# A change to a kernel

A Trainium2 kernel in Tile for eight cores. Each change is traced through the code before it is run; then its result is given, and at the end why.

## The inputs

From the reference program:

~~~python
kernel_name = 'mk_prb_d1_jaxref_r8_bfec6f'
_drawn_inputs = setup_float32
def setup_float32(seed: int=0):
    np.random.seed(seed)
    _w = jnp.asarray
    def _L0_attn_setup():
        import jax, jax.numpy as jnp
        import numpy as np
        HEAD_NUM = 16
        NEG_BIG = 1000000.0
        key = jax.random.key(0)
        ks = jax.random.split(key, 5)
        E = 128
        B, S = (1, 512)
        x = jax.random.normal(ks[0], (B, S, E), dtype=jnp.float32)
        W1 = jax.random.normal(ks[1], (E, 3 * E), dtype=jnp.float32) * (1.0 / np.sqrt(E))
        b1 = jax.random.normal(ks[2], (3 * E,), dtype=jnp.float32) * 0.02
        Wp = jax.random.normal(ks[3], (E, E), dtype=jnp.float32) * (1.0 / np.sqrt(E))
        bp = jax.random.normal(ks[4], (E,), dtype=jnp.float32) * 0.02
        return {'x': x, 'W1': W1, 'b1': b1, 'Wp': Wp, 'bp': bp}
    _L0_attn_in = _L0_attn_setup()
    def _L0_ffn_setup():
        import jax, jax.numpy as jnp
        import numpy as np
        TOP_K = 2
        def _ffn(x, gw, uw, dw):
            return jax.nn.silu(x @ gw.T) * (x @ uw.T) @ dw.T
        key = jax.random.key(0)
        ks = jax.random.split(key, 8)
        w = lambda k, shape: jax.random.normal(k, shape, jnp.float32) * 0.02
        return dict(x=jax.random.normal(ks[0], (4, 256, 128), jnp.float32), gate_w=w(ks[1], (8, 128)), expert_gate=w(ks[2], (8, 352, 128)), expert_up=w(ks[3], (8, 352, 128)), expert_down=w(ks[4], (8, 128, 352)), shared_gate=w(ks[5], (352, 128)), shared_up=w(ks[6], (352, 128)), shared_down=w(ks[7], (128, 352)))
    _L0_ffn_in = _L0_ffn_setup()
    _d = {'L0_attn_x': _L0_attn_in['x'], 'L0_attn_W1': _L0_attn_in['W1'], 'L0_attn_b1': _L0_attn_in['b1'], 'L0_attn_Wp': _L0_attn_in['Wp'], 'L0_attn_bp': _L0_attn_in['bp'], 'L0_ffn_gate_w': _L0_ffn_in['gate_w'], 'L0_ffn_expert_gate': _L0_ffn_in['expert_gate'], 'L0_ffn_expert_up': _L0_ffn_in['expert_up'], 'L0_ffn_expert_down': _L0_ffn_in['expert_down'], 'L0_ffn_shared_gate': _L0_ffn_in['shared_gate'], 'L0_ffn_shared_up': _L0_ffn_in['shared_up'], 'L0_ffn_shared_down': _L0_ffn_in['shared_down']}
    _x0 = _d['L0_attn_x']
    _d['L0_attn_x'] = jax.random.normal(jax.random.fold_in(jax.random.key(0), 1), (8, 512, 128), dtype=_x0.dtype)
    del _x0
    return _d
def setup_float32(seed=0):
    import zlib
    import numpy as np
    out = dict(_drawn_inputs(seed))
    spreads = {}
    factors = {'L0_attn_b1': 17.328,
     'L0_attn_bp': 15.961,
     'L0_ffn_gate_w': 8.0,
     'L0_ffn_expert_gate': 8.0,
     'L0_ffn_expert_up': 8.0,
     'L0_ffn_expert_down': 8.0,
     'L0_ffn_shared_gate': 5.959,
     'L0_ffn_shared_up': 5.908,
     'L0_ffn_shared_down': 5.937}
    for name, (base, spread) in spreads.items():
        noise = np.random.default_rng([zlib.crc32(name.encode()), seed]).standard_normal(out[name].shape)
        drawn = base * np.exp(spread * noise) if base else spread * noise
        out[name] = jnp.asarray(drawn.astype(out[name].dtype))
    for name, factor in factors.items():
        out[name] = (out[name] * factor).astype(out[name].dtype)
    return out
def setup_inputs():
    return {k: jnp.asarray(v).astype(jnp.bfloat16) for k, v in setup_float32(0).items()}
~~~

## The kernel

This version passes the check below.

~~~python
import numpy as np
from contextlib import ExitStack
from concourse import bass, mybir
from concourse.libnrt import (
    PhysicalAddress,
    TRN2_NUM_CORES_PER_NODE,
    get_dma_mask_from_physical,
    logical_to_physical_core_id,
)
from concourse.kernels.custom_comms.operand import DstId, remote_transfer
BF = mybir.dt.bfloat16
F32 = mybir.dt.float32
U32 = mybir.dt.uint32
ACTF = mybir.ActivationFunctionType
ALU = mybir.AluOpType
AX = mybir.AxisListType
ET = mybir.EngineType
NODE = TRN2_NUM_CORES_PER_NODE
SAFE = 60.0
PBUFS = 8
QKLEAD = 400
ORDER = []
def input_shard_spec():
    return {"L0_attn_x": (("core_a", "core_b", "hbm"), None, None)}
def _phys_of(node_id_4):
    return [logical_to_physical_core_id(l, node_id_4, trn_type="TRN2") for l in range(NODE)]
def slow_attention(nc, tc, pool, bad, qT, kT, v1, aS):
    V, G = nc.vector, nc.gpsimd
    qD = nc.dram_tensor("slow_qD", [128, 512], BF)
    kD = nc.dram_tensor("slow_kD", [128, 512], BF)
    vD = nc.dram_tensor("slow_vD", [16, 512, 8], BF)
    big = pool.tile([128, 16384], F32, name="slow_big")
    kvw = pool.tile([128, 8192], BF, name="slow_kvw")
    qn = pool.tile([128, 4, 8], BF, name="slow_qn")
    S = pool.tile([128, 4, 512], F32, name="slow_S")
    m = pool.tile([128, 4], F32, name="slow_m")
    o = pool.tile([128, 4, 8], F32, name="slow_o")
    e = pool.tile([128, 1], F32, name="slow_e")
    kB = kvw[:, 0:4096].rearrange("p (d k) -> p k d", d=8).unsqueeze(1).to_broadcast([128, 4, 512, 8])
    vB = kvw[:, 4096:8192].rearrange("p (k d) -> p d k", d=8).unsqueeze(1).to_broadcast([128, 4, 8, 512])
    rv = nc.values_load(bad[0:1, 0:1], engines=[ET.DVE, ET.Pool], min_val=0, max_val=1,
                        skip_runtime_bounds_check_because="the flag is the 0/1 result of a comparison and only branched on")
    with tc.If(rv != 0):
        V.memset(e[:], float(np.e))
        G.dma_start(out=qD[:, :], in_=qT[:])
        G.dma_start(out=kD[:, :], in_=kT[:])
        for b in range(4):
            G.dma_start(out=vD[:, 128 * b:128 * b + 128, :].rearrange("h p d -> p h d"), in_=v1[:, b, :, 0:8])
        for h in range(16):
            for s in range(4):
                G.dma_start(out=qn[:, s, :], in_=qD[8 * h:8 * h + 8, 128 * s:128 * s + 128].rearrange("d p -> p d"))
            G.dma_start(out=kvw[:, 0:4096], in_=kD[8 * h:8 * h + 8, :].rearrange("d k -> (d k)").partition_broadcast(128))
            G.dma_start(out=kvw[:, 4096:8192], in_=vD[h].rearrange("k d -> (k d)").partition_broadcast(128))
            t = big[:].rearrange("p (s k d) -> p s k d", s=4, d=8)
            V.tensor_tensor(out=t, in0=qn[:].unsqueeze(2).to_broadcast([128, 4, 512, 8]), in1=kB, op=ALU.mult)
            V.tensor_reduce(out=S[:], in_=t, axis=AX.X, op=ALU.add)
            G.affine_select(out=S[:], in_=S[:], compare_op=ALU.is_ge, fill=-1.0e6, base=0,
                            pattern=[[128, 4], [-1, 512]], channel_multiplier=1)
            V.tensor_reduce(out=m[:], in_=S[:], axis=AX.X, op=ALU.max)
            V.tensor_tensor(out=S[:], in0=S[:], in1=m[:].unsqueeze(2).to_broadcast([128, 4, 512]), op=ALU.subtract)
            G.tensor_tensor(out=S[:].rearrange("p s k -> p (s k)"), in0=e[:].to_broadcast([128, 2048]),
                            in1=S[:].rearrange("p s k -> p (s k)"), op=ALU.pow)
            V.tensor_reduce(out=m[:], in_=S[:], axis=AX.X, op=ALU.add)
            t = big[:].rearrange("p (s d k) -> p s d k", s=4, d=8)
            V.tensor_tensor(out=t, in0=S[:].unsqueeze(2).to_broadcast([128, 4, 8, 512]), in1=vB, op=ALU.mult)
            V.tensor_reduce(out=o[:], in_=t, axis=AX.X, op=ALU.add)
            V.reciprocal(out=m[:], in_=m[:])
            V.tensor_tensor(out=aS[:, :, h, :], in0=o[:], in1=m[:].unsqueeze(2).to_broadcast([128, 4, 8]), op=ALU.mult)
def kernel(tc, ins, outs):
    with ExitStack() as ctx:
        _body(ctx, tc, ins, outs)
def _body(ctx, tc, ins, outs):
    nc = tc.nc
    out = outs[0]
    x_d = ins["L0_attn_x"]
    W1, b1, Wp, bp = ins["L0_attn_W1"], ins["L0_attn_b1"], ins["L0_attn_Wp"], ins["L0_attn_bp"]
    gate_w = ins["L0_ffn_gate_w"]
    eg, eu, ed = ins["L0_ffn_expert_gate"], ins["L0_ffn_expert_up"], ins["L0_ffn_expert_down"]
    sg, su, sd = ins["L0_ffn_shared_gate"], ins["L0_ffn_shared_up"], ins["L0_ffn_shared_down"]
    OFF = (0, 128, 224)
    cp = ctx.enter_context(tc.sbuf_pool(name="const", bufs=1))
    wk = ctx.enter_context(tc.sbuf_pool(name="work", bufs=1))
    sp = ctx.enter_context(tc.sbuf_pool(name="silu", bufs=25))
    pp = ctx.enter_context(tc.sbuf_pool(name="probs", bufs=PBUFS))
    psS = ctx.enter_context(tc.psum_pool(name="psS", bufs=4))
    psU = ctx.enter_context(tc.psum_pool(name="psU", bufs=2))
    psA = ctx.enter_context(tc.psum_pool(name="psA", bufs=1))
    psM = ctx.enter_context(tc.psum_pool(name="psM", bufs=1))
    ctx.enter_context(tc.manual_schedule(engines={ET.PE, ET.Activation, ET.DVE, ET.Pool, ET.SP}))
    mm = nc.tensor.matmul
    x = cp.tile([128, 4, 128], BF, name="x")
    xv = x_d[0].rearrange("(t p) f -> p t f", p=128)
    nc.sync.dma_start(out=x[:, 0:2, :], in_=xv[:, 0:2, :])
    nc.scalar.dma_start(out=x[:, 2:4, :], in_=xv[:, 2:4, :])
    gw_n = cp.tile([8, 128], BF, name="gw_n")
    nc.sync.dma_start(out=gw_n[:], in_=gate_w[:, :])
    def tload(name, dram2d):
        t = cp.tile([128, 1, dram2d.shape[0]], BF, name=name)
        nc.sync.dma_start_transpose(out=t[:], in_=dram2d)
        return t
    sgT = tload("sgT", sg[:, :])
    egf = eg.rearrange("e h f -> (e h) f")
    euf = eu.rearrange("e h f -> (e h) f")
    edf = ed.rearrange("e f h -> (e f) h")
    egT = [tload("egT0", egf[0:1408, :]), tload("egT1", egf[1408:2816, :])]
    suT = tload("suT", su[:, :])
    euT0 = tload("euT0", euf[0:1408, :])
    dT = [tload(f"edT{i}", edf[:, o:o + 128]) for i, o in enumerate(OFF)]
    euT = [euT0, cp.tile([128, 1, 1408], BF, name="euT1")]
    ident = cp.tile([128, 128], BF, name="ident")
    nc.gpsimd.memset(ident[:], 0.0)
    nc.gpsimd.affine_select(out=ident[:], in_=ident[:], compare_op=ALU.not_equal, fill=1.0, base=0,
                            pattern=[[-1, 128]], channel_multiplier=1)
    tri = cp.tile([128, 128], BF, name="tri")
    iota8 = cp.tile([128, 8], F32, name="iota8")
    nc.gpsimd.iota(iota8[:], pattern=[[1, 8]], base=0, channel_multiplier=0, allow_small_or_imprecise_dtypes=True)
    w1 = cp.tile([128, 384], BF, name="w1")
    nc.gpsimd.dma_start(out=w1[:], in_=W1[:, :])
    b1c = cp.tile([128, 3], BF, name="b1c")
    for k in range(3):
        nc.gpsimd.dma_start(out=b1c[:, k:k + 1], in_=b1[:].rearrange("(h k d o) -> k h d o", k=3, d=8, o=1)[k])
    maskc = nc.inline_tensor(
        np.array([[1.0 if (p // 8) % 4 == m else 0.0 for m in range(4)] +
                  [1.0 if p // 8 == h else 0.0 for h in range(16)] for p in range(128)], dtype=np.float32),
        name="maskc")
    mrow = cp.tile([128, 20], F32, name="mrow")
    nc.gpsimd.dma_start(out=mrow[:], in_=maskc[:, :])
    w1p = cp.tile([128, 3, 16, 8], BF, name="w1p")
    nc.gpsimd.tensor_copy(out=w1p[:].rearrange("p k h d -> p h k d"),
                          in_=w1[:].rearrange("p (h k d) -> p h k d", k=3, d=8))
    w1v = [w1p[:, k].rearrange("p h d -> p (h d)") for k in range(3)]
    sdn = cp.tile([128, 352], BF, name="sdn")
    nc.gpsimd.dma_start(out=sdn[:], in_=sd[:, :])
    wp = cp.tile([128, 128], BF, name="wp")
    nc.gpsimd.dma_start(out=wp[:], in_=Wp[:, :])
    bpb = cp.tile([128, 128], BF, name="bpb")
    nc.gpsimd.dma_start(out=bpb[:], in_=bp[:].partition_broadcast(128))
    xr = cp.tile([128, 2, 2, 128], BF, name="xr")
    nc.gpsimd.dma_start(out=xr[:], in_=x_d[0].rearrange("(h p e) f -> p h e f", p=128, e=2))
    b1f = wk.tile([128, 3], F32, name="b1f")
    nc.gpsimd.tensor_copy(out=b1f[:], in_=b1c[:])
    bqs = wk.tile([128, 1], F32, name="bqs")
    nc.gpsimd.tensor_scalar(out=bqs[:], in0=b1f[:, 0:1], scalar1=float(8 ** -0.5), scalar2=1.0, op0=ALU.mult,
                            op1=ALU.mult)
    onesq = cp.tile([128, 128], BF, name="onesq")
    nc.vector.memset(onesq[:], 1.0)
    v1 = cp.tile([128, 4, 16, 9], BF, name="v1")
    nc.vector.memset(v1[:], 1.0)
    eps = cp.tile([128, 1], F32, name="eps")
    nc.vector.memset(eps[:], 1e-5)
    warm = psS.tile([128, 512], F32, name="warm", tag="s")
    vflat = v1[:].rearrange("p b h d -> p (b h d)")[:, 0:512]
    def warmup(n):
        for k in range(n):
            mm(warm[:], onesq[:], vflat, start=True, stop=True)
    warmup(4)
    tp2 = psM.tile([128, 4 * 128 + 8], BF, name="tp2", tag="m")
    for t in range(4):
        nc.tensor.transpose(tp2[:, t * 128:(t + 1) * 128], x[:, t, :], ident[:])
    nc.tensor.transpose(tp2[:, 512:520], gw_n[:], ident[0:8, 0:8])
    st = wk.tile([128, 4, 6], F32, name="st")
    mv = wk.tile([128, 4, 2], F32, name="mv")
    std = wk.tile([128, 4], F32, name="std")
    rstd = wk.tile([128, 4], F32, name="rstd")
    xn = wk.tile([128, 4, 128], BF, name="xn")
    xnT = wk.tile([128, 512], BF, name="xnT")
    xT = wk.tile([128, 520], BF, name="xT")
    gwT = xT[:, 512:520]
    for hf in range(2):
        for t in (2 * hf, 2 * hf + 1):
            nc.vector.bn_stats(out=st[:, t, :], in_=x[:, t, :])
        for t in (2 * hf, 2 * hf + 1):
            nc.vector.bn_aggr(out=mv[:, t, :], in_=st[:, t, :])
        h2 = slice(2 * hf, 2 * hf + 2)
        nc.scalar.activation(out=std[:, h2], in_=mv[:, h2, 1], func=ACTF.Sqrt, bias=eps[:], scale=1.0)
        if hf == 0:
            nc.scalar.copy(out=xT[:], in_=tp2[:])
    warmup(2)
    tps = [psS.tile([128, 2, 128], BF, name=f"tp{h}", tag="s") for h in range(2)]
    for hf in range(2):
        h2 = slice(2 * hf, 2 * hf + 2)
        nc.vector.reciprocal(out=rstd[:, h2], in_=std[:, h2])
        for j in range(2):
            t = 2 * hf + j
            nc.vector.tensor_scalar(out=xn[:, t, :], in0=x[:, t, :], scalar1=mv[:, t, 0:1], scalar2=rstd[:, t:t + 1],
                              op0=ALU.subtract, op1=ALU.mult)
            nc.tensor.transpose(tps[hf][:, j, :], xn[:, t, :], ident[:])
        if hf == 0:
            warmup(1)
    for hf in range(2):
        nc.vector.tensor_copy(out=xnT[:, 256 * hf:256 * hf + 256], in_=tps[hf][:])
    acc = psA.tile([128, 4, 128], F32, name="acc")
    use_ring = ["s"]
    def bank(shape, dtype, name):
        r = use_ring[0]
        return (psS if r == "s" else psU).tile(shape, dtype, name=name, tag=r)
    def piece(p0, p1, e, o):
        if e == 0:
            return p0, p1, sgT[:, 0, o:o + p1 - p0], suT[:, 0, o:o + p1 - p0], e
        hh, c = (e - 1) // 4, 352 * ((e - 1) % 4) + o
        return p0, p1, egT[hh][:, 0, c:c + p1 - p0], euT[hh][:, 0, c:c + p1 - p0], e
    blocks = [([piece(0, 128, 0, o)], i, 0) for i, o in enumerate(OFF)]
    for hh in range(2):
        for e in range(4 * hh + 1, 4 * hh + 5):
            blocks += [([piece(0, 128, e, OFF[i])], i, e) for i in range(2)]
        for j in range(3):
            e = 4 * hh + 1 + j
            blocks.append(([piece(0, 32, 4 * hh + 4, 256 + 32 * j), piece(32, 64, e, 256), piece(64, 96, e, 288),
                            piece(96, 128, e, 320)], 2, e))
    NB = len(blocks)
    sil = [None] * NB
    sdT = cp.tile([128, 3, 128], BF, name="sdT")
    def gate(b):
        g = psS.tile([128, 512], F32, name="g", tag="s")
        for p0, p1, gw, _, _ in blocks[b][0]:
            mm(g[p0:p1], gw, xnT[:], start=True, stop=True, skip_group_check=True)
        s = sp.tile([128, 512], BF, name="s", tag="sil")
        nc.scalar.activation(out=s[:], in_=g[:], func=ACTF.Silu)
        sil[b] = s
    xe = [xnT] + [wk.tile([128, 512], BF, name=f"xe{e}") for e in range(8)]
    def up(b):
        s = sil[b]
        u = bank([128, 512], F32, name="u")
        for p0, p1, _, uw, e in blocks[b][0]:
            mm(u[p0:p1], uw, xe[e][:], start=True, stop=True, skip_group_check=True)
        nc.vector.tensor_tensor(out=s[:], in0=u[:], in1=s[:], op=ALU.mult)
    first = [True]
    def down(b):
        _, i, e = blocks[b]
        dw = sdT[:, i, :] if e == 0 else dT[i][:, 0, 128 * (e - 1):128 * e]
        hv = sil[b][:].rearrange("p (h q e) -> p h e q", h=2, e=2)
        for h in range(2):
            for par in range(2):
                mm(acc[:, 2 * h + par, :], hv[:, h, par, :], dw, start=first[0], stop=False, skip_group_check=True)
                first[0] = False
    def router():
        lps = psM.tile([128, 5, 8], F32, name="lps", tag="m")
        for t in range(4):
            mm(lps[:, t, :], xT[:, t * 128:(t + 1) * 128], gwT, start=(t == 0), stop=True, skip_group_check=True)
        mm(lps[:, 4, :], onesq[:], gwT, start=False, stop=True, skip_group_check=True)
        ls = wk.tile([128, 5, 8], F32, name="ls")
        nc.vector.tensor_copy(out=ls[:], in_=lps[:])
        t1 = wk.tile([128, 4, 8], F32, name="t1")
        nc.vector.tensor_tensor(out=t1[:], in0=ls[:, 4:5, :].to_broadcast([128, 4, 8]),
                                in1=mv[:, :, 0:1].to_broadcast([128, 4, 8]), op=ALU.mult)
        lg = wk.tile([128, 4, 8], F32, name="lg")
        nc.vector.tensor_tensor(out=lg[:], in0=ls[:, 0:4, :], in1=t1[:], op=ALU.subtract)
        mx = wk.tile([128, 4, 8], F32, name="mx")
        for t in range(4):
            nc.vector.max(out=mx[:, t, :], in_=lg[:, t, :])
        dl = wk.tile([128, 4], F32, name="dl")
        nc.vector.tensor_tensor(out=dl[:], in0=mx[:, :, 0], in1=mx[:, :, 1], op=ALU.subtract)
        ix = wk.tile([128, 4, 8], U32, name="ix")
        for t in range(4):
            nc.vector.max_index(out=ix[:, t, :], in_max=mx[:, t, :], in_values=lg[:, t, :])
        dls = wk.tile([128, 4], F32, name="dls")
        nc.vector.tensor_tensor(out=dls[:], in0=dl[:], in1=rstd[:], op=ALU.mult)
        th = wk.tile([128, 4], F32, name="th")
        ixf = wk.tile([128, 4, 2], F32, name="ixf")
        nc.vector.tensor_copy(out=ixf[:], in_=ix[:, :, 0:2])
        c1 = wk.tile([128, 4, 8], F32, name="c1")
        c2 = wk.tile([128, 4, 8], F32, name="c2")
        io = iota8[:].unsqueeze(1).to_broadcast([128, 4, 8])
        for k, c in ((0, c1), (1, c2)):
            nc.vector.tensor_tensor(out=c[:], in0=io, in1=ixf[:, :, k:k + 1].to_broadcast([128, 4, 8]),
                                    op=ALU.is_equal)
        def rest():
            nc.scalar.activation(out=th[:], in_=dls[:], func=ACTF.Tanh, scale=0.5)
            w12 = wk.tile([128, 2, 4], F32, name="w12")
            nc.vector.tensor_scalar(out=w12[:, 0, :], in0=th[:], scalar1=0.5, scalar2=0.5, op0=ALU.mult, op1=ALU.add)
            nc.vector.tensor_scalar(out=w12[:, 1, :], in0=th[:], scalar1=-0.5, scalar2=0.5, op0=ALU.mult, op1=ALU.add)
            for k, c in ((0, c1), (1, c2)):
                nc.vector.tensor_tensor(out=c[:], in0=c[:], in1=w12[:, k, :].unsqueeze(2).to_broadcast([128, 4, 8]),
                                        op=ALU.mult)
            comb = wk.tile([128, 4, 8], BF, name="comb")
            nc.vector.tensor_tensor(out=comb[:], in0=c1[:], in1=c2[:], op=ALU.add)
            return comb
        return rest
    st_ = {}
    def j_kv(which, dst, bias, scale):
        def f():
            ps = bank([128, 512], F32, name=f"ps{which}")
            mm(ps[:], w1v[which], xnT[:], start=True, stop=True)
            nc.vector.tensor_scalar(out=dst[:], in0=ps[:], scalar1=bias, scalar2=scale, op0=ALU.add, op1=ALU.mult)
        return f
    qT = wk.tile([128, 512], BF, name="qT")
    kT = wk.tile([128, 512], BF, name="kT")
    kz = [wk.tile([128, 512], BF, name=f"kz{m}") for m in range(4)]
    nc.gpsimd.memset(tri[:], 1.0)
    nc.gpsimd.affine_select(out=tri[:], in_=tri[:], compare_op=ALU.is_ge, fill=0.0, base=0,
                            pattern=[[1, 128]], channel_multiplier=-1)
    hsel = cp.tile([128, 16], BF, name="hsel")
    nc.gpsimd.tensor_copy(out=hsel[:], in_=mrow[:, 4:20])
    def j_k():
        j_kv(1, kT, b1f[:, 1:2], 1.0)()
        for m in range(4):
            nc.gpsimd.tensor_scalar(out=kz[m][:], in0=kT[:], scalar1=mrow[:, m:m + 1], scalar2=1.0, op0=ALU.mult,
                                    op1=ALU.mult)
    def j_v():
        vps = psM.tile([128, 4, 128], F32, name="vps", tag="m")
        for b in range(4):
            mm(vps[:, b, :], xnT[:, b * 128:(b + 1) * 128], w1v[2], start=(b == 0), stop=True, skip_group_check=True)
        nc.vector.tensor_copy(out=v1[:, :, :, 0:8], in_=vps[:].rearrange("p b (h d) -> p b h d", d=8))
    combB = wk.tile([128, 8, 512], BF, name="combB")
    xb = wk.tile([128, 4, 128], F32, name="xb")
    def j_comb():
        comb = st_["comb"]
        cps = bank([8, 512], BF, name="cps")
        for t in range(4):
            nc.tensor.transpose(cps[:, t * 128:(t + 1) * 128], comb[:, t, :], ident[:])
        combT = wk.tile([8, 512], BF, name="combT")
        nc.vector.tensor_copy(out=combT[:], in_=cps[:])
        combD = nc.dram_tensor("combD", [8, 512], BF)
        nc.sync.dma_start(out=combD[:, :], in_=combT[:])
        nc.sync.dma_start_transpose(out=euT[1][:], in_=euf[1408:2816, :])
        nc.sync.dma_start(out=combB[:, 2:5, :], in_=combD[2:5, :].partition_broadcast(128))
        nc.sync.dma_start(out=combB[:, 5:8, :], in_=combD[5:8, :].partition_broadcast(128))
        dv = dT[2][:, 0, :].rearrange("p (h e f) -> p h e f", h=2, e=4)
        for j in range(3):
            nc.gpsimd.tensor_copy(out=dv[0:32, :, j, :], in_=dv[32 + 32 * j:64 + 32 * j, :, 3, :])
        nc.gpsimd.tensor_tensor(out=xb[:], in0=xr[:].rearrange("p h e f -> p (h e) f"),
                                in1=bpb[:].unsqueeze(1).to_broadcast([128, 4, 128]), op=ALU.add)
        for e in range(3, 6):
            x_late(e)
    def x_late(e):
        eng = nc.gpsimd if e < 6 else nc.vector
        eng.tensor_tensor(out=xe[e][:], in0=combB[:, e - 1, :], in1=xnT[:], op=ALU.mult)
    def j_xe(e):
        def f():
            bps = bank([128, 512], F32, name="bps")
            for t in range(4):
                mm(bps[:, t * 128:(t + 1) * 128], st_["comb"][:, t, e - 1:e].to_broadcast([128, 128]), ident[:],
                   start=(t == 0), stop=True, skip_group_check=True)
            nc.vector.tensor_tensor(out=xe[e][:], in0=bps[:], in1=xnT[:], op=ALU.mult)
        return f
    def j_sd():
        sps = psM.tile([128, 3, 128], BF, name="sps", tag="m")
        for i, o in enumerate(OFF):
            nc.tensor.transpose(sps[:, i, :], sdn[:, o:o + 128], ident[:])
        nc.vector.tensor_copy(out=sdT[:], in_=sps[:])
        nc.vector.memset(sdT[0:32, 2, :], 0.0)
    qkm = wk.tile([128, 2], F32, name="qkm")
    bnd = wk.tile([128, 1], BF, name="bnd")
    def bound():
        for c, t in ((0, qT), (1, kT)):
            nc.vector.tensor_reduce(out=qkm[:, c:c + 1], in_=t[:], axis=AX.X, op=ALU.max, apply_absolute_value=True)
        nc.vector.tensor_tensor(out=bnd[:], in0=qkm[:, 0:1], in1=qkm[:, 1:2], op=ALU.mult)
    def j_q():
        j_kv(0, qT, b1f[:, 0:1], float(8 ** -0.5))()
    aS = wk.tile([128, 4, 16, 8], BF, name="aS")
    nc.gpsimd.memset(aS[:], 0.0)
    gath = [cp.tile([128, 8, 2, 128], BF, name=f"gath{i}") for i in range(3)]
    def j_guard():
        bdp = psM.tile([128, 16], F32, name="bdp", tag="m")
        mm(bdp[:], bnd[:].to_broadcast([128, 128]), hsel[:], start=True, stop=True)
        okh = wk.tile([128, 16], F32, name="okh")
        nc.vector.tensor_scalar(out=okh[:], in0=bdp[:], scalar1=SAFE, scalar2=None, op0=ALU.is_lt)
        okm = wk.tile([128, 1], F32, name="okm")
        nc.vector.tensor_reduce(out=okm[:], in_=okh[:], axis=AX.X, op=ALU.min)
        bad = wk.tile([128, 1], U32, name="bad")
        nc.vector.tensor_scalar(out=bad[:], in0=okm[:], scalar1=0.5, scalar2=None, op0=ALU.is_lt)
        slow_attention(nc, tc, wk, bad, qT, kT, v1, aS)
        st_["bad"] = bad
        st_["cc"] = ctx.enter_context(tc.collective(
            replica_groups=[list(range(8))], shared_outs=[g[:] for g in gath], sems=3))
    units = []
    for i in (1, 0, 2, 3):
        ent = [(m, b) for m in range(4) for b in range(i + 1)]
        for c in range(0, len(ent), 4):
            units.append((i, ent[c:c + 4], c + 4 >= len(ent)))
    U = len(units)
    Ps, avs = {}, {}
    def selects(n):
        i, ent, last = units[n]
        nd = sum(1 for m, b in ent if b == i)
        return [579] * 2 if i == 0 else [351] * 2 if i == 1 else [351] * nd
    def qk(n):
        i, ent, last = units[n]
        S = [psS.tile([128, 512], F32, name="S", tag="s") for j in range(4)]
        order = [(0, 0), (0, 1), (0, 2), (1, 0), (1, 1), (1, 2), (2, 0), (2, 1), (2, 2), (3, 0), (3, 1), (3, 2),
                 (0, 3), (1, 3), (2, 3), (3, 3)]
        for c, j in order:
                m, b = ent[c]
                mm(S[j][:, c * 128:(c + 1) * 128], kz[m][32 * j:32 * j + 32, b * 128:(b + 1) * 128],
                   qT[32 * j:32 * j + 32, i * 128:(i + 1) * 128], start=(c == 0), stop=True, skip_group_check=True)
        dg = [c for c, (m, b) in enumerate(ent) if b == i]
        for j in range(4):
            k = j % 2
            if k == 0:
                P = pp.tile([128, 2, 4, 128], BF, name="P", tag="P")
                Ps[n, j // 2] = P
            nc.scalar.activation(out=P[:, k].rearrange("p c q -> p (c q)"), in_=S[j][:], func=ACTF.Exp)
            if n == U - 1 and j >= 2:
                for c in dg:
                    nc.vector.tensor_tensor(out=P[:, k, c, :], in0=P[:, k, c, :], in1=tri[:], op=ALU.mult)
                continue
            if i <= 1:
                nc.gpsimd.affine_select(out=P[:, k, i::i + 1, :], in_=P[:, k, i::i + 1, :], compare_op=ALU.is_ge,
                                        fill=0.0, base=0, pattern=[[0, len(dg)], [1, 128]], channel_multiplier=-1)
            elif k == 1:
                for c in dg:
                    nc.gpsimd.affine_select(out=P[:, 0:2, c, :], in_=P[:, 0:2, c, :],
                                            compare_op=ALU.is_ge, fill=0.0, base=0, pattern=[[0, 2], [1, 128]],
                                            channel_multiplier=-1)
    osb = [wk.tile([128, 2, 128], BF, name=f"osb{h}") for h in range(3)]
    aT = [wk.tile([128, 256], BF, name=f"aT{h}") for h in range(2)]
    ats = {}
    def avu(n, h):
        i, ent, last = units[n]
        P = Ps[n, h]
        if i not in avs:
            avs[i] = [psM.tile([128, 16, 9], F32, name="av", tag="m"), True]
        av = avs[i][0]
        for k in range(2):
            j = 2 * h + k
            for c, (m, b) in enumerate(ent):
                mm(av[:, 4 * j + m, :], P[:, k, c, :], v1[:, b, 4 * j + m, :], start=avs[i][1], stop=True,
                   skip_group_check=True)
                avs[i][1] = False
        last = last and h == 1
        if last:
            rec = wk.tile([128, 16], F32, name=f"rec{i}")
            nc.vector.reciprocal(out=rec[:], in_=av[:, :, 8])
            a = wk.tile([128, 16, 8], BF, name=f"a{i}")
            nc.vector.tensor_tensor(out=a[:], in0=av[:, :, 0:8], in1=rec[:].unsqueeze(2).to_broadcast([128, 16, 8]),
                                    op=ALU.mult)
            nc.vector.copy_predicated(out=a[:].rearrange("p h d -> p (h d)"), mask=st_["bad"][:].to_broadcast([128, 128]),
                                      data=aS[:, i].rearrange("p h d -> p (h d)"))
            ats[i] = a
    def tr(i):
        atp = bank([128, 128], BF, name="atp")
        nc.tensor.transpose(atp[:], ats[i][:].rearrange("p h d -> p (h d)"), ident[:])
        nc.vector.tensor_scalar(out=aT[i // 2][:, (i % 2) * 128:(i % 2) * 128 + 128], in0=atp[:],
                                scalar1=b1f[:, 2:3], scalar2=None, op0=ALU.add)
    PIECE = ((0, 0, 128), (1, 0, 64), (1, 64, 128))
    def finish(k):
        hf, p0, p1 = PIECE[k]
        av_ = aT[hf][:].rearrange("p (q e) -> p e q", e=2)
        for par in range(2):
            mm(acc[p0:p1, 2 * hf + par, :], av_[:, par, p0:p1], wp[:], start=False, stop=True, skip_group_check=True)
        nc.vector.tensor_tensor(out=osb[k][p0:p1], in0=acc[p0:p1, 2 * hf:2 * hf + 2, :],
                                in1=xb[p0:p1, 2 * hf:2 * hf + 2, :], op=ALU.add)
    T = {"PE": 0, "ACT": 400, "DVE": 0, "POOL": 3000}
    LAT = 120
    done = {}
    ring = {"s": [0] * 4, "u": [0] * 2}
    rp = {"s": 0, "u": 0}
    psm = [0]
    INF = 1 << 40
    def at(*evs):
        return max([done.get(e, INF) for e in evs] + [0])
    def use(eng, ready, cost):
        T[eng] = max(T[eng], ready + LAT) + cost
        return T[eng]
    def slot_free(tag, n):
        r = ring[tag]
        return max([r[(rp[tag] + k) % len(r)] for k in range(n)] + [0])
    def take(free_at, tag=None):
        tag = tag or use_ring[0]
        ring[tag][rp[tag] % len(ring[tag])] = free_at
        rp[tag] += 1
    for k, v in dict(w0=0, w1=1530, su=2330, eu0=4230, ed0=5330, ed1=6730, eu1=9730).items():
        done[k] = v
    todo = {}
    def job(name, kind, deps, slots, cost, fn, post):
        todo[name] = (kind, deps, slots, cost, fn, post)
    def p_dve(ev, cost=600, slot=True):
        def post(t):
            r = use("DVE", t, cost)
            if slot:
                take(r)
            done[ev] = r
        return post
    def g_job(b):
        def post(t):
            r = use("ACT", t, 478)
            take(r, "s")
            done[f"sil{b}"] = r
        e = blocks[b][2]
        job(f"gate{b:02d}", "act", ["w1"] if e > 4 else ["w0"], 1, 264, lambda: gate(b), post)
    for b in range(NB):
        g_job(b)
    def p_router(t):
        done["onehot"] = use("DVE", t, 2100)
        st_["rest"] = st_["rest_"]
    def f_router():
        st_["rest_"] = router()
    job("a_router", "now", [], 0, 130, f_router, p_router)
    def f_comb0():
        st_["comb"] = st_["rest"]()
    def p_comb0(t):
        a = use("ACT", done["onehot"] - 500, 100)
        done["comb"] = use("DVE", a, 800)
    job("b_comb", "now", ["sil02"], 0, 0, f_comb0, p_comb0)
    def p_cps(t):
        r = use("DVE", t, 331)
        take(r)
        use("POOL", 7930, 900)
        done["ed2"] = T["POOL"]
        done["xb"] = use("POOL", 0, 1105)
        for e in range(3, 9):
            done[f"cB{e}"] = max(r + (5400 if e < 6 else 6600), 11130 if e < 6 else 12330)
            if e < 6:
                done[f"xe{e}"] = use("POOL", done[f"cB{e}"], 1105)
    job("c_comb", "dve0", ["comb"], 1, 264, j_comb, p_cps)
    def p_k(t):
        r = use("DVE", t, 600)
        take(r)
        done["kT"] = r
        for m in range(4):
            done[f"kz{m}"] = use("POOL", r, 659)
    job("d_k", "dve1", [], 1, 263, j_k, p_k)
    for e in (1, 2):
        job(f"e_xe{e}", "dve0", ["comb"], 1, 264, j_xe(e), p_dve(f"xe{e}"))
    def p_q(t):
        r = use("DVE", t, 600)
        take(r)
        done["qT"] = r
    job("f_q", "dve2", ["kT"], 1, 263, j_q, p_q)
    def p_m(ev, cost):
        def post(t):
            psm[0] = use("DVE", t, cost)
            done[ev] = psm[0]
        return post
    job("g_v", "m2", ["onehot"], 0, 264, j_v, p_m("v", 600))
    job("h_sd", "m1", ["onehot"], 0, 200, j_sd, p_m("sd", 350))
    def p_guard(t):
        r = use("DVE", t, 600)
        psm[0] = r - 400
        done["guard"] = max(use("DVE", r, 1350), use("POOL", r, 1500))
        use("POOL", 0, 1000)
        done["guard_"] = t
    for e in (6, 7, 8):
        job(f"e_xe{e}", "x", [f"cB{e}", f"mul{2 * e}"], 0, 0, lambda e=e: x_late(e),
            lambda t, e=e: done.__setitem__(f"xe{e}", use("DVE", t, 335)))
    job("i_bound", "x", ["qT", "kT", f"sil{NB - 3}"], 0, 0, bound,
        lambda t: done.__setitem__("bnd", use("DVE", done["qT"], 1500)))
    job("i_guard", "m3", ["bnd", "v", "sd", "xb"], 0, 30, j_guard, p_guard)
    def u_job(b):
        e = blocks[b][2]
        deps = [f"sil{b}", "su" if e == 0 else "eu0" if e < 5 else "eu1"] + \
            [f"xe{p[4]}" for p in blocks[b][0] if p[4]]
        job(f"up{b:02d}", "up", deps, 1, 266, lambda: up(b), p_dve(f"mul{b}"))
        job(f"down{b:02d}", "down", [f"mul{b}", "sd" if e == 0 else f"ed{blocks[b][1]}"], 0, 266, lambda: down(b),
            lambda t: done.__setitem__(f"down{b}", t))
    xe.append(None) if len(xe) < 9 else None
    for b in range(NB):
        u_job(b)
    def q_job(n):
        def post(t):
            sel = selects(n)
            b3 = ring["s"][(rp["s"] + 3) % 4]
            end3 = max(t, b3 + LAT) + 270
            if n == 0:
                T["ACT"] += 1283
            for j in range(4):
                r = use("ACT", t if j < 3 else end3, 478)
                take(r, "s")
                if n == U - 1 and j >= 2:
                    r = use("DVE", r, 130)
                elif units[n][0] <= 1:
                    r = use("POOL", r, sel[0])
                elif j % 2 == 1:
                    for c in sel:
                        r = use("POOL", r, c)
                done[f"p{2 * n + j // 2}"] = r
            done[f"qk{n}"] = T["PE"] = end3
        deps = ["qT"] + [f"kz{m}" for m in range(4)] + ([f"qk{n - 1}"] if n else [f"sil{b}" for b in range(NB)])
        if 2 * n + 1 >= PBUFS:
            deps.append(f"av{2 * n + 1 - PBUFS}")
        job(f"qk{n:02d}", "act", deps, 3, 350, lambda: qk(n), post)
        for h in range(2):
            a_job(n, h)
    def a_job(n, h):
        me = 2 * n + h
        def apost(t):
            done[f"av{me}"] = t
            if units[n][2] and h == 1:
                i = units[n][0]
                psm[0] = use("DVE", t, 1000)
                done[f"a{i}"] = psm[0]
        firsts[me] = h == 0 and (n == 0 or units[n - 1][2])
        job(f"av{me:02d}", "av", [f"p{me}", "v", "guard_"] + ([f"av{me - 1}"] if me else []), 0, 230,
            lambda: avu(n, h), apost)
    firsts = {}
    for n in range(U):
        q_job(n)
    for i in range(4):
        job(f"tr{i}", "tr", [f"a{i}"], 1, 70, lambda i=i: tr(i), p_dve(f"aT{i}", 190))
    for k, need in enumerate((("aT0", "aT1"), ("aT2",), ("aT3",))):
        job(f"zfin{k}", "fin", list(need) + [f"down{b}" for b in range(NB)], 0, 140,
            lambda k=k: finish(k), lambda t: use("DVE", t, 340))
    while todo:
        now = T["PE"]
        cand = []
        rings = {}
        gates_left = sum(1 for n in todo if n.startswith("gate")) > 3
        for name, (kind, deps, slots, cost, fn, post) in todo.items():
            if name == "b_comb":
                r = 0 if "sil2" in done else INF
            else:
                r = at(*deps) + (LAT if deps else 0)
            if kind[0] == "m" or (kind == "av" and firsts[int(name[2:])]):
                r = max(r, psm[0] + LAT)
            if slots:
                if kind == "act":
                    r = max(r, slot_free("s", slots) + LAT)
                    if slots == 3:
                        r = max(r, slot_free("s", 4) + LAT - QKLEAD)
                else:
                    if kind == "tr":
                        fs = INF
                    fs, fu = slot_free("s", slots), slot_free("u", slots)
                    if gates_left and fs < fu and fs <= now:
                        r = max(r, fs + LAT)
                        rings[name] = "s"
                    else:
                        r = max(r, fu + LAT)
                        rings[name] = "u"
            if r >= INF:
                continue
            s = max(now, r)
            aback, dback = T["ACT"] - s, T["DVE"] - s
            if s > now + 40:
                pr = 100 + (s - now) / 1000
            elif kind in ("now", "tr", "fin"):
                pr = 0
            elif kind == "act":
                pr = 1 if aback < 1300 else 33
            elif kind in ("dve0", "m1"):
                pr = 2 if dback < 700 else 30
            elif kind == "av":
                pr = 3
            elif kind in ("dve1", "dve2"):
                pr = 3 if dback < 700 else 30
            elif kind in ("m2", "m3"):
                pr = 4 if dback < 700 else 30
            elif kind == "x":
                pr = 4 if dback < 700 else 31
            elif kind == "up":
                pr = 5 if dback < 700 else 12 if dback < 1500 else 34
            else:
                pr = 10
            cand.append((pr, name, s))
        assert cand, (sorted(todo), done)
        pr, name, s = min(cand)
        kind, deps, slots, cost, fn, post = todo.pop(name)
        use_ring[0] = rings.get(name, "u")
        fn()
        T["PE"] = s + cost
        post(T["PE"])
        if ORDER is not None:
            ORDER.append((round(s), name, T["ACT"], T["DVE"], T["POOL"]))
    cc = st_["cc"]
    print('ORDER', *ORDER, sep='\n')
    ov = out.rearrange("r (h p e) f -> p r h e f", h=2, e=2)
    for arm in tc.SwitchCoreId([ET.Pool, ET.SP], n=2 * NODE):
        phys = _phys_of(arm.node_id_4 & 1)
        lg_ = arm.logical % NODE
        r = lg_ % 8
        root = phys[lg_ - r]
        if r == 0:
            inc = sum(bin(get_dma_mask_from_physical(phys[lg_ + k], root)).count("1") for k in range(1, 8))
            cc.wait_entry_barrier(synchronizes=[g[:] for g in gath])
            for k, (hf, p0, p1) in enumerate(PIECE):
                nc.sync.dma_start(out=ov[p0:p1, 0, hf], in_=osb[k][p0:p1])
                cc.wait_inc(cc.sems[k], inc, acquire=[gath[k][p0:p1]])
                nc.sync.dma_start(out=ov[p0:p1, 1:8, hf], in_=gath[k][p0:p1, 1:8])
        else:
            pa = PhysicalAddress.from_phys(root)
            for k, (hf, p0, p1) in enumerate(PIECE):
                cc.remote_dma_fused([remote_transfer(
                    dst_ids=[DstId(rid=pa.rid, pnc=pa.pnc)],
                    dma_engine_mask=get_dma_mask_from_physical(phys[lg_], root),
                    remote_sem=cc.sems[k].sem, src=osb[k][p0:p1], dst=gath[k][p0:p1, r])])
~~~

## The check

Each version is built for the chip and then run in the instruction-level simulator with its race detector on. The run must end, and the outputs must be finite and agree with the reference within bounds. A version can fail by a data race, a semaphore race, a deadlock, NaN or inf, wrong values, a read of memory that it has not written, or a refusal by the build. The simulator fills memory that was never written with NaN and refuses most reads of bytes that still belong to an earlier tile. Tile gives a tile its slot at its first write; tiles of one tag take their slots in the order in which the code first writes them, while other ready work may be reordered; a deadlock over slots is found when the kernel is built. The race detector takes semaphore waits and drains, with what follows from them, as order. Queue order serves between TensorE's matmuls and transposes, except in the row-tile case below; on another engine it does not order a compute instruction's write after an earlier compute instruction's read, whatever the distance. It also counts as data races, when nothing orders them, two engines on one PSUM bank and 32-partition quadrant, reads included; two matmuls from different row tiles of one tiling mode into one bank and quadrant; and two Pool instructions in which different Q7 cores both read or both write the same 16 partitions, the cores being counted from each operand's start partition. A wait on an engine's compute instruction covers its earlier compute instructions. Most reads of SBUF or PSUM bytes last written under another tensor's name are refused, padding included.

## Change 1, to the kernel above

~~~diff
--- before.py
+++ after.py
@@ -19,13 +19,13 @@
 SAFE = 60.0
 PBUFS = 8
 QKLEAD = 400
-ORDER = []
+ORDER = None
 def input_shard_spec():
     return {"L0_attn_x": (("core_a", "core_b", "hbm"), None, None)}
 def _phys_of(node_id_4):
     return [logical_to_physical_core_id(l, node_id_4, trn_type="TRN2") for l in range(NODE)]
 def slow_attention(nc, tc, pool, bad, qT, kT, v1, aS):
-    V, G = nc.vector, nc.gpsimd
+    G = nc.gpsimd
     qD = nc.dram_tensor("slow_qD", [128, 512], BF)
     kD = nc.dram_tensor("slow_kD", [128, 512], BF)
     vD = nc.dram_tensor("slow_vD", [16, 512, 8], BF)
@@ -36,12 +36,14 @@
     m = pool.tile([128, 4], F32, name="slow_m")
     o = pool.tile([128, 4, 8], F32, name="slow_o")
     e = pool.tile([128, 1], F32, name="slow_e")
+    neg1 = pool.tile([128, 1], F32, name="slow_neg1")
     kB = kvw[:, 0:4096].rearrange("p (d k) -> p k d", d=8).unsqueeze(1).to_broadcast([128, 4, 512, 8])
     vB = kvw[:, 4096:8192].rearrange("p (k d) -> p d k", d=8).unsqueeze(1).to_broadcast([128, 4, 8, 512])
-    rv = nc.values_load(bad[0:1, 0:1], engines=[ET.DVE, ET.Pool], min_val=0, max_val=1,
+    rv = nc.values_load(bad[0:1, 0:1], engines=[ET.Pool], min_val=0, max_val=1,
                         skip_runtime_bounds_check_because="the flag is the 0/1 result of a comparison and only branched on")
     with tc.If(rv != 0):
-        V.memset(e[:], float(np.e))
+        G.memset(e[:], float(np.e))
+        G.memset(neg1[:], -1.0)
         G.dma_start(out=qD[:, :], in_=qT[:])
         G.dma_start(out=kD[:, :], in_=kT[:])
         for b in range(4):
@@ -52,20 +54,38 @@
             G.dma_start(out=kvw[:, 0:4096], in_=kD[8 * h:8 * h + 8, :].rearrange("d k -> (d k)").partition_broadcast(128))
             G.dma_start(out=kvw[:, 4096:8192], in_=vD[h].rearrange("k d -> (k d)").partition_broadcast(128))
             t = big[:].rearrange("p (s k d) -> p s k d", s=4, d=8)
-            V.tensor_tensor(out=t, in0=qn[:].unsqueeze(2).to_broadcast([128, 4, 512, 8]), in1=kB, op=ALU.mult)
-            V.tensor_reduce(out=S[:], in_=t, axis=AX.X, op=ALU.add)
+            G.tensor_tensor(out=t, in0=qn[:].unsqueeze(2).to_broadcast([128, 4, 512, 8]), in1=kB, op=ALU.mult)
+            for w in (4, 2, 1):
+                G.tensor_tensor(out=t[:, :, :, 0:w], in0=t[:, :, :, 0:w], in1=t[:, :, :, w:2 * w], op=ALU.add)
+            G.tensor_copy(out=S[:], in_=t[:, :, :, 0])
             G.affine_select(out=S[:], in_=S[:], compare_op=ALU.is_ge, fill=-1.0e6, base=0,
                             pattern=[[128, 4], [-1, 512]], channel_multiplier=1)
-            V.tensor_reduce(out=m[:], in_=S[:], axis=AX.X, op=ALU.max)
-            V.tensor_tensor(out=S[:], in0=S[:], in1=m[:].unsqueeze(2).to_broadcast([128, 4, 512]), op=ALU.subtract)
+            r = big[:, 0:2048].rearrange("p (s k) -> p s k", s=4)
+            y = big[:, 2048:3072].rearrange("p (s k) -> p s k", s=4)
+            def fold(src, is_max):
+                w = 256
+                while w:
+                    lo, hi = src[:, :, 0:w], src[:, :, w:2 * w]
+                    if is_max:
+                        G.tensor_tensor(out=y[:, :, 0:w], in0=hi, in1=lo, op=ALU.subtract)
+                        G.tensor_scalar(out=y[:, :, 0:w], in0=y[:, :, 0:w], scalar1=0.0, scalar2=None, op0=ALU.max)
+                        hi = y[:, :, 0:w]
+                    G.tensor_tensor(out=r[:, :, 0:w], in0=lo, in1=hi, op=ALU.add)
+                    src, w = r, w // 2
+            fold(S[:], True)
+            G.tensor_tensor(out=S[:], in0=S[:], in1=r[:, :, 0:1].to_broadcast([128, 4, 512]), op=ALU.subtract)
             G.tensor_tensor(out=S[:].rearrange("p s k -> p (s k)"), in0=e[:].to_broadcast([128, 2048]),
                             in1=S[:].rearrange("p s k -> p (s k)"), op=ALU.pow)
-            V.tensor_reduce(out=m[:], in_=S[:], axis=AX.X, op=ALU.add)
+            fold(S[:], False)
+            G.tensor_tensor(out=m[:], in0=r[:, :, 0], in1=neg1[:].to_broadcast([128, 4]), op=ALU.pow)
             t = big[:].rearrange("p (s d k) -> p s d k", s=4, d=8)
-            V.tensor_tensor(out=t, in0=S[:].unsqueeze(2).to_broadcast([128, 4, 8, 512]), in1=vB, op=ALU.mult)
-            V.tensor_reduce(out=o[:], in_=t, axis=AX.X, op=ALU.add)
-            V.reciprocal(out=m[:], in_=m[:])
-            V.tensor_tensor(out=aS[:, :, h, :], in0=o[:], in1=m[:].unsqueeze(2).to_broadcast([128, 4, 8]), op=ALU.mult)
+            G.tensor_tensor(out=t, in0=S[:].unsqueeze(2).to_broadcast([128, 4, 8, 512]), in1=vB, op=ALU.mult)
+            w = 256
+            while w:
+                G.tensor_tensor(out=t[:, :, :, 0:w], in0=t[:, :, :, 0:w], in1=t[:, :, :, w:2 * w], op=ALU.add)
+                w //= 2
+            G.tensor_copy(out=o[:], in_=t[:, :, :, 0])
+            G.tensor_tensor(out=aS[:, :, h, :], in0=o[:], in1=m[:].unsqueeze(2).to_broadcast([128, 4, 8]), op=ALU.mult)
 def kernel(tc, ins, outs):
     with ExitStack() as ctx:
         _body(ctx, tc, ins, outs)
@@ -527,7 +547,7 @@
     def p_guard(t):
         r = use("DVE", t, 600)
         psm[0] = r - 400
-        done["guard"] = max(use("DVE", r, 1350), use("POOL", r, 1500))
+        done["guard"] = use("POOL", r, 1500)
         use("POOL", 0, 1000)
         done["guard_"] = t
     for e in (6, 7, 8):
@@ -652,7 +672,6 @@
         if ORDER is not None:
             ORDER.append((round(s), name, T["ACT"], T["DVE"], T["POOL"]))
     cc = st_["cc"]
-    print('ORDER', *ORDER, sep='\n')
     ov = out.rearrange("r (h p e) f -> p r h e f", h=2, e=2)
     for arm in tc.SwitchCoreId([ET.Pool, ET.SP], n=2 * NODE):
         phys = _phys_of(arm.node_id_4 & 1)
~~~

### Trace

1. The hunks, in order.
 - `ORDER = None`: a host-side list; no device memory.
 - `G = nc.gpsimd` replaces `V, G`: the slow path loses its DVE handle.
 - `neg1 = pool.tile([128, 1], F32, name="slow_neg1")`: one new tile in `wk`.
 - `values_load(..., engines=[ET.Pool])`: the flag goes to one engine's register; `e` and `neg1` are set by Pool memsets in the `If`.
 - Head loop: products, sums, maximum, reciprocal and the `aS` write move to Pool; views `r` and `y` of `big` are new.
 - `p_guard`: the host model no longer adds 1350 to `T["DVE"]`.
 - The `print('ORDER', ...)` line goes.

2. Does `ORDER = None` break the host code? The append stands under `if ORDER is not None:`, and `print('ORDER', *ORDER, ...)`, which would unpack None, is deleted. No other use is printed.

3. Is a `V` left behind in `slow_attention`? The new body uses `G.memset`, `G.dma_start`, `G.tensor_tensor`, `G.tensor_copy`, `G.tensor_scalar` and `G.affine_select`. Every former `V.` line is a minus line, so no NameError arises.

4. Does the new tile fit? It holds 4 bytes per partition, 32 with padding.
 - Const: about 26784, plus `gath` at 3 x 4096 = 12288, giving 39072.
 - `silu`: 25 x 1024 = 25600. `probs`: 8 x 2048 = 16384.
 - `wk`: the slow tiles are 65536 + 16384 + 64 + 8192 + 32 + 128 + 32 + 32 = 90400, the rest about 35168, together 125568.
 - The total is about 206624 bytes. The Trainium skill's SBUF page gives roughly 208 KiB usable, 212992 bytes, which leaves about 6.2 KiB.

5. Can the branch run on Pool alone? Every instruction inside `with tc.If(rv != 0):` is now issued on `nc.gpsimd`, DMAs included. No DVE instruction in the block needs a register that DVE did not load. `bad` is written by DVE in `j_guard` before `values_load` reads it.

6. Are the operands legal on Pool? All are SBUF tiles; the Trainium skill's PSUM rule against Pool is not touched.
 - `t[:, :, :, 0:w]` is [128,4,512,w]: a partition and three free dims, as in the old DVE product.
 - `kB` and `vB` keep their 0-step broadcast over `s` or `d`.
 - `ALU.pow` on Pool already stood in the slow path; the second use has `r[:, :, 0]` of shape [128,4] and `neg1` broadcast to [128,4].
 - `G.tensor_scalar(... scalar2=None, op0=ALU.max)` is a new form: the other Pool `tensor_scalar` lines pass `scalar2=1.0, op1=ALU.mult`, while the DVE lines use `scalar2=None`. The Trainium skill does not say that Pool lacks the one-operation form, and no printed line refuses it. A small doubt remains.

7. Score sum. For `w` = 4, 2, 1: `t[..0:4] += t[..4:8]`, then `t[..0:2] += t[..2:4]`, then `t[..0:1] += t[..1:2]`. Output and `in0` are the same elements and `in1` is disjoint, so no partial overlap exists. All eight products come from the multiply just before. `S` takes `t[:, :, :, 0]`, shape [128,4,512].

8. Does `fold` read unwritten bytes or spoil its own input? `r` is `big[:, 0:2048]` and `y` is `big[:, 2048:3072]`, 4 x 256, both under the name `slow_big` and disjoint.
 - First trip, w=256: `y` = S[256:512] - S[0:256], clamped at 0; `r[0:256]` = S[0:256] + `y`.
 - Middle, w=16: `y[0:16]` from `r[16:32]` and `r[0:16]`, both written at w=32 or earlier.
 - Last, w=1: `r[0]` from `r[0]` and `r[1]`; then `w` becomes 0.
 The scores were copied to `S` before `t`'s bytes are overwritten. The final product rewrites all of `big` after `m` has taken `r[:, :, 0]`.

9. Is the maximum right with the -1e6 fill? lo + max(hi - lo, 0) is max(lo, hi) apart from rounding. Causal masking keeps keys k <= query, so a masked lo means a masked hi at a larger index; the damaging case of a filled lo and a live hi does not occur. The shift cancels in the softmax in any case.

10. Sum and output. `fold(S[:], False)` adds halves into `r`; pow with -1 gives the reciprocal. The product sum folds 512 keys at w = 256 down to 1 in place, `o` takes index 0, and `aS[:, :, h, :]` is [128,4,8]. The values match the removed reductions.

11. Do Pool neighbours race? The Trainium skill's GPSIMD page warns that consecutive Pool instructions do not synchronise the cores when one reads partitions that another core wrote. Here every compute operand starts at partition 0 over 128 partitions, so core k meets only its own 16, and Tile places the waits between Pool instructions that conflict on the same bytes. DMA against compute (`kvw`, `qn` refilled for head h+1) crosses processors; Tile tracks those accesses and places the waits, with no `tile_critical` present.

12. Removed waits: the DVE/Pool handoffs on `big`, `S` and `m` go because both sides are now Pool. `aS` is now written by Pool and read on DVE by `copy_predicated(... data=aS[:, i]...)`; that is a tracked access after the `If`. The Pool memset of `aS` precedes the block and covers the untaken branch.

13. Can the changed host clock produce a bad emission order? `done["guard"]` has no consumer; `av` jobs depend on `guard_`, still set. A lower `T["DVE"]` may move `up` or `x` jobs.
 - Tag "m", one buffer: `i_guard` needs `v` and `sd`, and every `av` needs `guard_`, so all other "m" tiles come first; `av` jobs are chained one by one.
 - `silu` has 25 buffers and NB = 3 + 2 x (8 + 3) = 25, so none is reused.
 - `probs`: `qk` n waits for `av{2n-7}`, which bounds it to 8.
 - Tags "s" and "u": each job emits its tile's readers within its own function.
 Any order that meets these deps has its readers emitted before a slot is reused. `zfin` still needs every `down`.

14. Weighing: no certain fault was found. The riskiest new access is the Pool write of `aS` read by DVE, closed by Tile's tracking of `aS` into `copy_predicated`. Next comes the one-operation Pool `tensor_scalar`, a possible build refusal without support in the printed lines. The forecast is that the build accepts it and the run agrees with the reference.

Verdict before the run: it passes the check (chance of passing: 84 in 100).

### Result

The version passed the check.

## Why change 1 passed

A near version was refused by the build:

~~~text
AssertionError: tensor_tensor on nc.gpsimd: max with in0 dt.float32, in1 dt.float32 and out dt.float32 has no Pool-engine datapath: with a floating-point out the Pool engine runs only pow, or add, subtract and mult on floating-point inputs (neuron-cc: NCC_IBIR766 "the Pool engine only supports pow/add/subtract/mult for float TensorTensor", or NCC_IXCG966 / NCC_IXCG083 when in0 is a 32- or 64-bit integer); use nc.vector.tensor_tensor
~~~

From that version to this one (the hunks that bear on the fault; 2 others are left out):

~~~diff
--- before.py
+++ after.py
@@ -60,16 +62,21 @@
                             pattern=[[128, 4], [-1, 512]], channel_multiplier=1)
             r = big[:, 0:2048].rearrange("p (s k) -> p s k", s=4)
-            def fold(src, op):
-                G.tensor_tensor(out=r[:, :, 0:256], in0=src[:, :, 0:256], in1=src[:, :, 256:512], op=op)
-                w = 128
+            y = big[:, 2048:3072].rearrange("p (s k) -> p s k", s=4)
+            def fold(src, is_max):
+                w = 256
                 while w:
-                    G.tensor_tensor(out=r[:, :, 0:w], in0=r[:, :, 0:w], in1=r[:, :, w:2 * w], op=op)
-                    w //= 2
-            fold(S[:], ALU.max)
+                    lo, hi = src[:, :, 0:w], src[:, :, w:2 * w]
+                    if is_max:
+                        G.tensor_tensor(out=y[:, :, 0:w], in0=hi, in1=lo, op=ALU.subtract)
+                        G.tensor_scalar(out=y[:, :, 0:w], in0=y[:, :, 0:w], scalar1=0.0, scalar2=None, op0=ALU.max)
+                        hi = y[:, :, 0:w]
+                    G.tensor_tensor(out=r[:, :, 0:w], in0=lo, in1=hi, op=ALU.add)
+                    src, w = r, w // 2
+            fold(S[:], True)
             G.tensor_tensor(out=S[:], in0=S[:], in1=r[:, :, 0:1].to_broadcast([128, 4, 512]), op=ALU.subtract)
             G.tensor_tensor(out=S[:].rearrange("p s k -> p (s k)"), in0=e[:].to_broadcast([128, 2048]),
                             in1=S[:].rearrange("p s k -> p (s k)"), op=ALU.pow)
-            fold(S[:], ALU.add)
-            G.tensor_copy(out=m[:], in_=r[:, :, 0])
+            fold(S[:], False)
+            G.tensor_tensor(out=m[:], in0=r[:, :, 0], in1=neg1[:].to_broadcast([128, 4]), op=ALU.pow)
             t = big[:].rearrange("p (s d k) -> p s d k", s=4, d=8)
             G.tensor_tensor(out=t, in0=S[:].unsqueeze(2).to_broadcast([128, 4, 8, 512]), in1=vB, op=ALU.mult)
@@ -79,5 +86,5 @@
                 w //= 2
             G.tensor_copy(out=o[:], in_=t[:, :, :, 0])
-            G.tensor_tensor(out=aS[:, :, h, :], in0=o[:], in1=m[:].unsqueeze(2).to_broadcast([128, 4, 8]), op=ALU.divide)
+            G.tensor_tensor(out=aS[:, :, h, :], in0=o[:], in1=m[:].unsqueeze(2).to_broadcast([128, 4, 8]), op=ALU.mult)
 def kernel(tc, ins, outs):
     with ExitStack() as ctx:
~~~

The change moves the whole fallback softmax onto Pool, and it could most easily have broken on the operation each new `G.tensor_tensor` asks for. The near version's message gives the rule: with a floating-point output, Pool's tensor_tensor runs only pow, or add, subtract and mult. It names `max`, which that version passed through `fold(S[:], ALU.max)`; its `op=ALU.divide` on float tiles is outside the same list, though the build stopped before naming it.

This version stays inside the list. The maximum is built as `op=ALU.subtract`, then `G.tensor_scalar(... scalar1=0.0, scalar2=None, op0=ALU.max)`, then `op=ALU.add`. The division becomes `in1=neg1[:].to_broadcast([128, 4]), op=ALU.pow` followed by `op=ALU.mult`, with `G.memset(neg1[:], -1.0)` written first. The accepted build shows that the max in `tensor_scalar` is legal where the tensor_tensor one is not.

The new scratch is safe as well: `y` is `big[:, 2048:3072]`, apart from `r` in `big[:, 0:2048]`, and `m` takes its value before `big` is refilled. All compute operands of the slow path start at partition 0, so each Q7 core meets only its own 16 partitions, and Tile places the waits between Pool instructions that conflict on the same bytes. Whether the check's inputs take the `If` is not shown by the result.

On a chip. No chip run of this version is shown, and a pass in the simulator leaves that open.

The trace in hindsight. The forecast was right. Step 6 was the deciding place, but it checked memories, shapes and `pow` without stating the operation list for float tensor_tensor; add, subtract and mult went unexamined against it. Its doubt about `scalar2=None` on Pool is settled by the pass: the build takes it. Two details of step 6 are wrong: `kB` and `vB` both broadcast over `s` alone, never over `d`, and only three of the DVE `tensor_scalar` lines (for `okh`, `bad` and `aT`) pass `scalar2=None`, while the others pass two operations.

Step 9's "a masked lo means a masked hi at a larger index" is true but argued only for the first trip, while later folds compare running maxima in `r`. It holds there too, since position j of `r` holds the maximum over a class whose smallest key is j, so a fully masked lo still means a fully masked hi.

Step 12 is false in naming DVE/Pool handoffs on `big` and `m`: in the old code DVE alone touched both, and of the slow path's own tiles only `S` and `e` passed between the two engines. Step 4's sums, marked there as approximate, recount to 206624 bytes from the printed tiles with 32-byte padding; the build's acceptance settles the space. Steps 7, 8, 10 and 13 recount correctly: NB is 25.

To carry over. When elementwise work moves from the Vector engine to Pool, check each float tensor_tensor's operation against Pool's list of pow, add, subtract and mult, and check separately any max placed in a tensor_scalar.
